# A change to a kernel

A Trainium2 kernel in raw Bass. Each change is traced through the code before it is run; then its result is given, and at the end why.

## The inputs

From the reference program:

~~~python
kernel_name = 'mk_flamingo_gated_d4_seqx_r8_5b54b5'
~~~

The reference program's inputs, by name, type and shape:

~~~text
x: float32 [32, 128, 128]
ctx_2048: float32 [32, 128, 256]
itok_Bx1_68_817: int32 [32, 1]
mask_BxS2_ik0: int32 [32, 128]
mask_BxS2_if0: int32 [32, 128]
g_xattn: float32 [4]
g_ffn: float32 [4]
L0_xattn_b: float32 [128]
L0_ffn_w1_w: float32 [512, 128]
L0_ffn_w1_s: float32 [512]
L0_ffn_w2_w: float32 [512, 128]
L0_ffn_w2_s: float32 [512]
L0_ffn_h1_w: float32 [512, 512]
L0_ffn_h1_s: float32 [512]
L0_ffn_h2_w: float32 [512, 512]
L0_ffn_h2_s: float32 [512]
L0_ffn_w3_w: float32 [128, 512]
L0_ffn_w3_s: float32 [128]
L1_xattn_w_qkv: float32 [384, 128]
L1_xattn_w_proj: float32 [128, 128]
L1_xattn_b_proj: float32 [128]
L1_ffn_g1: float32 [128]
L1_ffn_g2: float32 [128]
L1_ffn_w_down: float32 [128, 64]
L1_ffn_wq: float32 [64, 64]
L1_ffn_wk: float32 [64, 64]
L1_ffn_wv: float32 [64, 64]
L1_ffn_w_up: float32 [64, 128]
L1_ffn_router_w: float32 [128, 8]
L1_ffn_w1: float32 [8, 128, 256]
L1_ffn_w2: float32 [8, 256, 128]
L1_ffn_w3: float32 [8, 128, 256]
L2_xattn_b: float32 [1]
L2_ffn_gamma: float32 [128]
L2_ffn_beta: float32 [128]
L2_ffn_Wg: float32 [8, 128]
L2_ffn_bg: float32 [8]
L2_ffn_W1: float32 [8, 512, 128]
L2_ffn_b1: float32 [8, 512]
L2_ffn_W2: float32 [8, 128, 512]
L2_ffn_b2: float32 [8, 128]
L3_xattn_W_in: float32 [128, 128]
L3_xattn_b_in: float32 [128]
L3_xattn_g_res: float32 [128]
L3_xattn_g_init: float32 [256]
L3_ffn_w_gate: float32 [512, 128]
L3_ffn_w_up: float32 [512, 128]
L3_ffn_w_down: float32 [128, 512]
~~~

## The kernel

This version passes the check below. Parts that the changes do not touch are left out, as marked.

~~~python
from contextlib import ExitStack
import numpy as np
import concourse.bass as bass
from concourse import mybir
F32 = mybir.dt.float32
BF16 = mybir.dt.bfloat16
I32 = mybir.dt.int32
U32 = mybir.dt.uint32
F32R = mybir.dt.float32r
ALU = mybir.AluOpType
ACT = mybir.ActivationFunctionType
AX = mybir.AxisListType
B, S, D = 32, 128, 128
NP = B // 2
NG = B // 4
# ... lines 16 to 18 left out
BLK = 256
HALF = B * S // 2
ROWS = HALF + BLK
FULL = 2 * HALF // BLK
NBLK = FULL + 8
# ... lines 24 to 32 left out
def const_block():
# ... lines 34 to 63 left out
    put("blocks", np.broadcast_to(np.arange(NBLK, dtype=f)[None, :], (128, NBLK)))
# ... lines 65 to 72 left out
LANDING = {"xs": 2800, "x": 20000, "cst": 8000, "v": 6800, "cx": 5000, "moe": 9000, "k8": 5000, "q8": 5000, "ks": 5000, "scatter": 3500, "gy": 3500, "zero": 60000}
def reckon(s):
    k = s.kind
    A = s.get("A")
    f = {
# ... lines 78 to 86 left out
        "scores": lambda: (("pe", 230 + (220 if A.bias_i is not None or A.causal else 0)), ("dve", 720)),
        "max_parts": lambda: (("dve", 1050),),
        "max_rows": lambda: (("pe", 130), ("act", 290), ("sp", 1800)),
        "weights": lambda: (("pe", 230 + (220 if A.causal else 0)), ("act", 640 if A.bias_i is None else 720)),
        "sums": lambda: (("pe", 560 * len(s.blocks)),),
# ... lines 92 to 101 left out
        "vs_ones": lambda: (("pool", 6000 if s.q is None else 1550),),
# ... lines 103 to 159 left out
class Plan:
    def __init__(self):
# ... lines 162 to 171 left out
        self.end = 0
# ... lines 173 to 186 left out
    def do(self, kind, **fields):
        s = Step(kind=kind, **fields)
        self.steps.append(s)
        chain = reckon(s)
# ... lines 191 to 193 left out
        if chain[0][0] != "pe":
            need += [u.full for u in uses if u.full and u.full not in self.fresh]
        t = self.ready(need)
        for e, ns in chain:
            times[e] = self.clock[e] = t = max(self.clock[e], t + 100) + ns
        self.first, self.end = chain[0][0], t
        outs = [*self.fresh, *([s.done] if "done" in s else []), *[u.drained for u in uses if u.by in times]]
        for c in outs:
            if c:
                self.at[c] = self.landing(c[0]) + t if c[0].startswith("dma") else times.get(self.by.get(c[0]), t) + (150 if self.by.get(c[0]) == "pe" else 0)
# ... lines 204 to 206 left out
    def inc(self, eng, name):
# ... lines 208 to 210 left out
        self.at[c] = self.end
# ... lines 212 to 214 left out
    def dma(self, name, n=1):
        self.count[name] = self.count.get(name, 0) + 16 * n
        c = (name, self.count[name])
        self.at[c] = self.end + self.landing(name)
        self.fresh.append(c)
        self.made.append(c)
        return c
# ... lines 222 to 224 left out
        before = (f"free{bank}", n) if n else None
# ... lines 226 to 229 left out
    def now(self):
        return tuple(self.last[n] for n in ("pe", "dve", "act", "pool") if self.last[n])
# ... lines 232 to 236 left out
class Engine:
    def __init__(self, handle, sems, chain):
        self.e = handle
        self.sems = sems
        self.chain = chain
# ... lines 242 to 252 left out
    def step(self, ins):
        ins.then_inc(self.sems[self.chain], 1)
        self.n += 1
        return (self.chain, self.n)
# ... lines 257 to 259 left out
class Memory:
    def __init__(self, nc, ctx, io):
# ... lines 262 to 266 left out
        self.cst = sb("cst", [128, sum(w for _, w in CST.values())])
        self.X = sb("X", [128, B, D])
# ... lines 269 to 274 left out
        self.U = sb("U", [128, B, D])
# ... lines 276 to 289 left out
        self.cols = sb("cols", [128, sum(w for _, w in COLS)])
# ... lines 291 to 329 left out
        self.pidx = sb("pidx", [128, 2, 2, 32], I32)
# ... lines 331 to 357 left out
        def scratch(name, n=128):
            return nc.dram_tensor(name, [NP, 6, n, 256], BF16, kind="Internal").ap()
        self.scratch = {n: scratch(n) for n in ("sc_k", "sc_q0", "sc_q1", "sc_q3", "sc_s")}
        self.scratch |= {n: scratch(n, 64) for n in ("sc_f0", "sc_f1")}
        self.tok_rows = nc.dram_tensor("tok_rows", [SPARE + 8 * BLK, 128], F32, kind="Internal").ap()
        self.y_rows = [[nc.dram_tensor(f"y_rows{i}{h}", [NBLK * BLK, 128], F32, kind="Internal").ap() for h in range(2)] for i in range(2)]
# ... lines 364 to 366 left out
        self.buf = [[self.block_buffers(self.CF, 2048, self.CF[:, 5120:6144], 512), self.block_buffers(self.KF, 0, self.KF[:, 3072:4096], 512)],
                    [self.block_buffers(self.CF, 0, HBF[:, 0:2048], 1024)] * 2]
        self.buf[0][0].work, self.buf[0][1].work = self.CF[:, 5120:6144], self.KF[:, 3072:4096]
        self.buf[1][0].work = HBF[:, 3072:4096]
# ... lines 371 to 382 left out
        self.xf3 = [F[:, o:o + 512] for F, o, *_ in lanes]
        self.hT = [F[:, o + 512:o + 1024] for F, o, *_ in lanes]
        self.qn = [a[:, 0:256].bitcast(BF16) for a in self.hT]
        self.qT = [a[:, 256:512].bitcast(BF16) for a in self.hT]
        self.H = [[F[:, o + 512 * j:o + 512 * j + 512] for j in range(4)] for _, _, F, o, _, _ in lanes]
        self.q2 = [F[:, o:o + 1024].bitcast(BF16).rearrange("p (k w) -> p k w", k=4) for _, _, _, _, F, o in lanes]
# ... lines 389 to 394 left out
    def block_buffers(self, F, o, h, n):
        at_ = lambda first, w, k: [F[:, o + first + w * i:o + first + w * i + w] for i in range(k)]
        return Step(wc=at_(0, 512, 2), xs=at_(1024, 256, 3), xT=at_(1792, 256, 2), ys=at_(2304, 256, 3), h=[h[:, n * i:n * i + n] for i in range(2)])
# ... lines 398 to 407 left out
class Attention:
    def __init__(self, name, H, dh, vd, ctx_kb, self_kb, gi, bias_i=None, causal=False, base=0):
        self.name, self.H, self.dh, self.vd, self.gi = name, H, dh, vd, gi
        self.ctx, self.own, self.bias_i, self.causal, self.base = ctx_kb, self_kb, bias_i, causal, base
        self.R = 48 // H
        self.slots, self.side, self.every = 8, 2, 2
# ... lines 414 to 418 left out
    def at(self, p):
        return (p + self.base) % self.R
def make_plan():
    P = Plan()
    do, inc, dma, use, now = P.do, P.inc, P.dma, P.use, P.now
    side = []
# ... lines 425 to 429 left out
    def soon(fn, need=(), rank=2, tag=None, unit=None):
        at_ = next((i for i, x in enumerate(side) if x.rank > rank), len(side))
        side.insert(at_, Step(fn=fn, need=need, rank=rank, tag=tag, unit=(unit or fn).__qualname__))
    def run(x):
        side.remove(x)
# ... lines 435 to 438 left out
    def flush(tag):
        while any(x.tag == tag for x in side):
            run(next(x for x in side if x.tag == tag))
# ... lines 442 to 451 left out
    def run_side(n, rank=3):
        for k in range(n):
            x = next((x for x in side if x.rank <= rank and can(x)), None)
            if x is None:
# ... lines 456 to 458 left out
    def drain(done):
        while not done():
            if not run_side(1):
                t = min(max(P.ready(x.need() if callable(x.need) else x.need), P.clock["pe"] + 50) for x in side)
                P.idle(t)
# ... lines 464 to 472 left out
    def misc():
# ... lines 474 to 476 left out
    def chain(fns, rank=2, tag=None):
        def part(i):
            return fns[i] if isinstance(fns[i], tuple) else (fns[i], None)
        def go(i):
            P.made = []
            if part(i)[0]() is False:
                soon(lambda: go(i), later(), rank, tag)
            elif i + 1 < len(fns):
                fn, need = part(i + 1)
                soon(lambda: go(i + 1), tuple(P.made) if need is None else need, rank, tag, fn)
            else:
                fns.append(None)
        soon(lambda: go(0), part(0)[1] or (), rank, tag, part(0)[0])
    def add(line, fns, rank=2):
        if not line or line[-1] is None:
            line[:] = fns
            chain(line, rank)
# ... lines 494 to 514 left out
    def xs(b0, n):
# ... lines 516 to 518 left out
    def k_load(p):
        do("k_load", p=p, free=sp_free[p % 2])
        k_raw[p] = dma(f"dma_k{p % 2}")
    cut = (0, 4, 16, 32)
    def x_load(i):
        do("x_load", i=i, lo=cut[i], hi=cut[i + 1])
        t = dma(f"dma_x{i}")
# ... lines 526 to 530 left out
    t_cst = dma("dma_cst")
    k_load(1)
    do("ints_load")
    t_i = dma("dma_ints", 3)
# ... lines 535 to 537 left out
    t_g = dma("dma_g", 2)
    t_cols = dma("dma_cols")
    t_row1 = dma("dma_row1")
    t_w = {}
    def load_weights():
        do("weights_load")
        t_w["big"] = dma("dma_big", len(BIG))
        t_w["small"] = dma("dma_small", len(SMALL))
# ... lines 546 to 554 left out
    do("setup", cst=t_cst, ints=t_i, g=t_g, cols=t_cols, uses=biasu)
# ... lines 556 to 564 left out
    def norm_out(s, dst, free=None, done="normed", second=None, by="dve"):
        t = inc(by, f"{done}_{by}")
# ... lines 567 to 570 left out
    def transposed(k, n, need, free, scale=None, who=None):
        u = use(misc(), "act")
# ... lines 573 to 583 left out
    def store(parts, dests, p):
        c, t = parts
        n = sum(3 for _ in dests)
        comp_free[c] = dma(f"dma_comp{c}", n)
        do("parts_store", comp=c, need=t, dests=dests, p=p)
        return comp_free[c]
    def load_rows(A, tile, name, sc, p, need):
        n = 2 if A.dh == 16 else 1
        do("rows_load", A=A, tile=tile, name=name, sc=sc, p=p, need=need)
        return dma(f"dma_{name}{A.at(p)}", n)
    def load_v(p):
        k = p % 3
        do("v_load", p=p, k=k, free=vr_free[k])
        return dma(f"dma_v{k}")
# ... lines 598 to 608 left out
    def attention(A, prep, finish, may=lambda p, what: True, hold={}):
        H, n_s, n_st, lag = A.H, A.n_s, A.n_st, A.lag
        prepped, ready_m, wait_pv, got, coming = {}, {}, [], {}, {}
# ... lines 612 to 625 left out
        def m_turn(b, t):
            p, k = b // 2, b % 4
            u = use(misc(), "act")
            do("max_rows", A=A, b=b, k=k, need=t, use=u, free=mT_free[k], rows=prepped[p]["qk"], const=t_const)
            mcb_free[k] = u.full
            mT_free[k] = ready_m[b] = dma(f"dma_m{k}", 3)
        def st_unit(b, i):
# ... lines 633 to 641 left out
            if b2 == 1 and i == n_st - 1:
# ... lines 643 to 646 left out
                if A.own:
                    ks_free[A.at(p)] = u.full
            return (b, G, kb, slot, u.drained)
        def pv_unit(unit):
# ... lines 651 to 658 left out
            blocks = got.pop((b, G))
# ... lines 660 to 663 left out
            ts = [inc("pe", "summed") for _ in blocks]
            do("sums", A=A, b=b, G=G, blocks=[x[:2] for x in blocks], exps=tuple(x[2] for x in blocks), v=tuple(prepped[p]["v"]),
               free=pv_use[b].before if G == 0 else None)
            for (_, s, _), t in zip(blocks, ts):
                pt_free[s] = t
            if G == H // 4 - 1:
                if b2 == 1:
# ... lines 671 to 673 left out
                    if A.own:
# ... lines 675 to 677 left out
        def pv_turn(b, te):
            k = b % 2
            flush(("o", b - 1))
            u = use(misc(), "dve")
# ... lines 682 to 716 left out
        def loaded(p):
            if p - 1 in coming:
                loaded(p - 1)
# ... lines 720 to 725 left out
        def begin():
# ... lines 727 to 729 left out
        def go(hook=lambda t: None):
            drain(lambda: all(p in prepped for p in ahead))
# ... lines 732 to 734 left out
            for tstep in range(B + lag):
                hook(tstep)
                tasks = []
                if tstep < B:
# ... lines 739 to 741 left out
                order = sorted(((i + 0.5) / len(g), gi, f) for gi, g in enumerate(tasks) for i, f in enumerate(g))
# ... lines 743 to 746 left out
                for _, _, f in order:
                    r = f()
                    if r is not None:
# ... lines 750 to 753 left out
                    run_side(A.side, 2)
# ... lines 755 to 757 left out
                for pp in range(NP):
                    if load_step[pp] == tstep:
                        loaded(pp)
# ... lines 761 to 763 left out
            for b in (B - 2, B - 1):
                while any(x.tag == ("o", b) for x in side):
                    fill(next(x.need for x in side if x.tag == ("o", b)))
                    run(next(x for x in side if x.tag == ("o", b)))
        return begin, go, st_done, pv_done
    def prep_ctx(A, sc, first, given=lambda p: None):
        def prep(p):
            k = p % 2
            got = {}
            def n1():
                given(p)
                got["s"] = norm_in(("X", 2 * p), 2, xs(2 * p, 2), by="act")
            def n2():
# ... lines 777 to 790 left out
            return [n1, n2, *([lambda: k_split(p)] if first else []), qT, parts, keep, loads]
# ... lines 792 to 798 left out
    def finish_mm(n, wname, end):
        def finish(b, k, t):
            def turn():
                u = use(misc(), "act")
                do("o_turn", n=n, k=k, need=t, use=u, free=oT_free[k])
                rec_free[k] = u.full
                def mul():
                    u2 = use(misc(), "dve")
                    do("o_project", n=n, k=k, weight=wname, need=(u.drained, t_w["small"]), use=u2)
                    oT_free[k] = u2.full
                    end(b, k, u2)
# ... lines 810 to 814 left out
    AF = Attention("af", 16, 4, 4, 0, 1, None, causal=True, base=1)
    A2 = Attention("a2", 8, 16, 16, 1, 0, 2, bias_i=1)
    soon(load_weights, (), 1)
    begin0, run0, *_ = attention(A0, prep_ctx(A0, "sc_q0", True), finish_add(0))
# ... lines 819 to 826 left out
    def prep_x1(p):
        k = p % 2
        got = {}
        def n1():
            got["s"] = norm_in(("X", 2 * p), 2, xs(2 * p, 2), by="act")
        def n2():
            got["n"] = norm_out(got["s"], ("xn", k), xn_free[k], by="act")
        def n3():
            got["T"] = transposed(k, 2, got["n"], xT_free[k])
        def qk():
            ta = inc("act", "x1_q")
            u = use(misc(), "act")
# ... lines 839 to 847 left out
        def vv():
            u = use(misc(), "act")
# ... lines 850 to 858 left out
        return [n1, n2, n3, qk, parts, vv, keep, keep2, loads]
# ... lines 860 to 868 left out
    def ffn0():
        start_w = [tuple(pt_free), ()]
        now0 = now()
# ... lines 872 to 879 left out
        def n_(g):
            s = norm_in(("X", 4 * g), 4, (xs(4 * g, 4), fr["nf"]))
# ... lines 882 to 920 left out
        def add(g):
            u = use(bank(), "dve")
            do("f0_add", g=g, use=u, need=yt[g], x=xs(4 * g, 4))
# ... lines 924 to 934 left out
        for g in range(NG):
            if g + 2 < NG:
                n_(g + 2)
            if g + 1 < NG:
# ... lines 939 to 944 left out
            if g + 2 < NG:
                t_(g + 2)
            if g + 1 < NG:
                mix1(g + 1)
            down(g)
        add(NG - 1)
        end = now()
        pt_free[:] = [end] * 8
        q8_free[2], k8_free[2], ks_free[2] = inc("pool", "clear_pool"), inc("pool", "clear_pool"), inc("pool", "clear_pool")
        do("slot2_clear", need=end)
    t_zero = dma("dma_zero", 17)
    ffn0()
    pe_after_ffn0 = P.last["pe"]
    def prep_f1(p):
        k = p % 2
        got = {}
        def n1():
            got["s"] = norm_in(("X", 2 * p), 2, xs(2 * p, 2), twice="second")
        def n2():
# ... lines 964 to 966 left out
        def n3():
            got["n"] = norm_out(got["s"], ("xn", k), xn_free[k], second=(("U", 2 * p), got["u"]), by="act")
        def n4():
            got["T"] = transposed(k, 2, got["n"], xT_free[k], scale="g1")
        def cc():
            u = use(misc(), "act")
# ... lines 973 to 975 left out
        def qk():
            u = use(misc(), "dve")
# ... lines 978 to 983 left out
        def vv():
# ... lines 985 to 987 left out
            u = use(misc(), "act")
# ... lines 989 to 991 left out
        def loads():
            need = ks_free[AF.at(p)]
            if p < 3:
                do("ks_zero", A=AF, p=p, need=need)
                dma(f"dma_ks{AF.at(p)}")
# ... lines 997 to 999 left out
        return [n1, n2, n3, n4, cc, qk, parts, vv, keep, loads]
    def experts_of(i, **fields):
        return Step(i=i, placed=0, scatters=[0, 0], scattered=[None] * 2, sorted=[None] * 2, xf_free=[None] * 2, t_free=[None] * 2, stored=[None] * 2, loaded=[None] * 2, done=[None] * 2, **fields)
    E1 = experts_of(0, gi=5, chunks=2, xf=(("HB", 6), ("HB", 7)), t=(0, 1), weight="router_w", scale="g2", bcol=None, plus=None)
    E2 = experts_of(1, gi=6, chunks=4, xf=(("AT", 0), ("sp32", 0)), t=(2, 3), weight="WgT", scale="gamma", bcol="beta", plus=1e-8)
    def sorted_front(E, g):
        got, b0, k, h = {}, 4 * g, g % 2, g // 4
        def n0():
            got["s"] = norm_in(("X", b0), 4, xs(b0, 4), twice="second", by="act")
        def n1():
# ... lines 1010 to 1015 left out
        def n2():
            got["n"] = norm_out(got["s"], E.xf[k], (E.xf_free[k], E.begin), second=(("U", b0), got["u"]) if E.i else None, by="act")
        def n3():
            u = use(misc(), "act")
            do("gate_turn", g=g, xf=E.xf[k], t=E.t[k], use=u, need=got["n"], scale=E.scale, bcol=E.bcol, free=(E.t_free[k], E.begin))
            got["T"], got["turned"] = u.drained, u.full
        def n4():
            u = use(misc(), "dve")
# ... lines 1024 to 1026 left out
        def n5():
# ... lines 1028 to 1030 left out
        def n6():
# ... lines 1032 to 1035 left out
        def n8():
            u = use(misc(), "dve")
# ... lines 1038 to 1040 left out
        def base():
            d = inc("dve", "x")
            do("x_base", g=g, gi=E.gi, need=(xs(b0, 4), us(b0, 4), t_tg), done=d)
            for j in range(4):
                x_done[b0 + j] = d
        def n9(j):
            do("scatter", g=g, i=E.i, xf=E.xf[k], j=j, need=(got["n"], got["p"], t_zero, E1.loaded[h] if E.i else None))
            E.scattered[k] = dma(f"dma_scatter{k}", 2)
            if j < 3:
                return
            E.xf_free[k] = E.scattered[k], got["turned"]
            E.scatters[h] += 1
# ... lines 1053 to 1059 stand in the diff
        c = Step()
        def table():
            c.tab, c.idx = inc("dve", "block_table"), inc("dve", "y_index")
            do("block_table", i=E.i, h=h, need=(E.sorted[h], start), done=c.tab)
            do("y_index", i=E.i, h=h, done=c.idx)
# ... lines 1065 to 1071 stand in the diff
        def first(n):
            if n:
                load(n + 1)
            if n < NBLK:
                u = use(bank(), "act")
                do("block_turn", i=E.i, h=h, j=n, use=u, need=(loaded[n], start), free=up_full.get(n - 2))
                t_full[n], turned[n] = u.full, u.drained
                w_ready[n] = inc("act", "block_w")
                do("block_weights", i=E.i, h=h, j=n, need=(c.tab, t_w), free=up_full.get(n - 2), done=w_ready[n])
        def second(n):
            if 0 <= n - 1 < NBLK:
                j = n - 1
                who = "dve" if E.i == 0 else "act"
                ua, ub = use(bank(), who), use(bank(), who)
                t = inc("act", "block_tanh") if E.i == 0 else None
                do("block_up", i=E.i, h=h, j=j, ua=ua, ub=ub, need=(turned[j], w_ready[j]), tanh=t, h_free=(down_full.get(j - 2), c.idx))
                up_full[j] = ub.full
                h_done[j] = ub.drained
                if E.i == 0:
                    do("block_gate", i=E.i, h=h, j=j, ua=ua, ub=ub, tanh=t)
            if 0 <= n - 2 < NBLK:
                j = n - 2
                u = use(bank(), "act" if E.i == 0 else "dve")
# ... lines 1095 to 1101 stand in the diff
                E.done[h] = (*E.stored[h], down_full[NBLK - 1])
        return [(table, lambda: E.sorted[h]), loads, *[u for n in range(NBLK + 2) for u in (
            (lambda n=n: first(n), lambda n=n: loaded.get(n, ())),
            (lambda n=n: second(n), lambda n=n: (turned.get(n - 1, ()), w_ready.get(n - 1, ()), h_done.get(n - 2, ()))))]]
    fronts = [[], []]
    gy_free = [[None] * 8, [None] * 16]
    def gy_at(i, b):
        return b - 16 if i and b >= 16 else b % 8
    def fetch(E, b, free):
        k = gy_at(E.i, b)
        do("fetch", i=E.i, b=b, k=k, need=E.stored[b // 16], free=(free, gy_free[E.i][k]))
        return dma(f"dma_gy{E.i}{k}", 2)
# ... lines 1114 to 1118 left out
    def end_f1(b, k, u):
        do("f1_end", b=b, k=k, use=u, need=u_done[b])
        u_done[b] = u.drained
        if b % 4 == 3:
            add(fronts[b // 4 % 2], sorted_front(E1, b // 4))
    may = lambda p, what: 13 + p in st_x1 if what == "loads" else what != "vv" or 12 + p in pv_x1
    AF.slots = 6
    begin_f1, run_f1, *_ = attention(AF, prep_f1, finish_mm(64, "w_up", end_f1), may=may)
    run_x1(lambda t: begin_f1() if t == 28 else None)
    t_2 = {}
    do("moe1_load", need=pe_after_ffn0)
    t_m = dma("dma_moe1", 2)
    E1.begin = now()
# ... lines 1132 to 1144 stand in the diff
            add(fronts[b // 4 % 2], sorted_front(E2, b // 4))
# ... lines 1146 to 1152 stand in the diff
            return None
        if E1.stored[b // 16] is None or b - 8 >= added1[0]:
            return False
        got1[b] = fetch(E1, b, after_f1)
        return None
    def add1(b):
        if b < added1[0]:
            return None
        if b not in got1:
            return False
        combine(E1, b, got1[b])
        added1[0] += 1
        return None
    def given2(p):
        for b in range(added1[0], 2 * p + 2):
            fetch1(b)
            add1(b)
    do("moe2_small_load")
    t_2["bg"] = dma("dma_bg")
    do("k8_ones", need=E1.done[0])
    k8_ones = inc("act", "clear_act"), inc("pool", "clear_pool")
    q8_free[:] = [after_f1] * 6
# ... lines 1175 to 1183 stand in the diff
            drain(lambda: E1.stored[1] is not None)
# ... lines 1185 to 1195 stand in the diff
        def lane(k, w):
            free.update({f"{n}{k}": w for n in ("hT", "xf", "qn", "sil0", "sil1", "sc")})
            free.update({(n, k, j): w for n in ("h", "q2") for j in range(4)})
        lane(0, w)
        lane(1, w)
        def w0():
            do("q_load", need=w)
            tok["w"] = dma("dma_q", 3)
            tok["row0"] = dma("dma_bin")
            tok["row1"] = dma("dma_ginit")
            tok["const"] = inc("dve", "q_const")
        def m0():
            u = use(misc(), "dve")
# ... lines 1209 to 1215 left out
        def w2():
            u = use(misc(), "dve")
# ... lines 1218 to 1224 left out
        setup = [w0, m0, w1, w2, lambda: w3(0), lambda: w3(1), lambda: w3(2)]
        def context(g):
            got, c = {}, g % 2
            def c0():
                do("cx_load", g=g, c=c, free=free["cx", c])
                got["c"] = dma(f"dma_cx{c}")
            def c1():
                got["e"] = inc("dve", "ends")
                do("ends", g=g, c=c, need=(tok["bidx"], free["eb", c]), done=got["e"])
            def c2():
                u = use(misc(), "dve")
                do("end_marks", g=g, c=c, use=u, need=(got["e"], tok["const"]))
                free["eb", c] = u.full
                got["bm"] = u.drained
            def c3():
                got["s"] = norm_in(("CX", c), 4, got["c"], rms=True, by="act")
            def c4():
                u = use(misc(), "dve")
                got["gm"] = inc("dve", "picks")
                do("picks", g=g, c=c, use=u, need=got["bm"], free=free["gm", c], done=got["gm"])
            def c5():
                t = norm_out(got["s"], ("UP", c), free["up", c], by="act")
                free["cx", c] = t
                got["u"] = inc("dve", "up_scaled")
                do("up_scale", c=c, need=(t, tok["row1"]), done=got["u"])
            def c6():
                u = use(misc(), "act")
                do("depool", c=c, use=u, need=got["u"], free=free["dd", c])
                free["up", c] = u.full
                got["d"] = u.drained
            def c7():
                u = use(misc(), "dve")
                do("pick_rows", g=g, c=c, use=u, need=(got["gm"], got["d"]), free=tok["row0"])
                free["dd", c] = free["gm", c] = u.full
                tok["r", g] = u.drained
            return [c0, c1, c2, c3, c4, c5, c6, c7]
        def own(g):
# ... lines 1262 to 1265 left out
            def x0():
                got["s"] = norm_in(("X", b0), 4, xs(b0, 4), twice="both", by="act")
            def x1():
                got["x"] = norm_out(got["s"], ("xf3", k), free[f("xf")], by="act")
            def x3():
                u = use(misc(), "act")
                do("x3_turn", k=k, use=u, need=got["x"], free=free[f("hT")])
                free[f("xf")], got["h"] = u.full, u.drained
            def x4():
                if ("r", g) not in tok:
                    return False
                u = use(misc(), "dve")
                d = inc("dve", "x")
                do("x3_add", g=g, k=k, use=u, need=(got["h"], t_w["small"]), r=tok["r", g], x=(xs(b0, 4), t_tg), done=d)
# ... lines 1280 to 1282 left out
            def f0():
                got["s"] = norm_in(("X", b0), 4, xs(b0, 4), by="act")
            def f1():
# ... lines 1286 to 1294 left out
            def f3():
                u = use(misc(), "act")
                do("quant_turn", k=k, use=u, need=got["q"], free=None)
                got["qT"] = u.drained
            def up(j):
                sl = f(f"sil{j % 2}")
                ua, ub = use(misc(), "act" if silu else "dve"), use(misc(), "dve")
# ... lines 1302 to 1315 left out
            def turn(j):
                u = use(misc(), "act")
                do("h_turn", k=k, j=j, use=u, need=got["q2", j])
                free["q2", k, j], got["T", j] = u.full, u.drained
            def down(j):
                u = use(misc(), "dve")
                b = b0 + j
                do("q_down", k=k, j=j, b=b, use=u, need=got["T", j], so=(got["so"], x_done[b]))
                free["h", k, j] = u.full
                x_done[b] = u.drained
                if j == 3:
                    free[f("sc")] = u.drained
                    do("out_store", g=g, need=(u.drained, xs(b0, 4)))
                    dma("dma_out")
            def step(f, j):
                return lambda: f(j)
            units = [x0, x1, x3, x4, f0, f1, f2, f3, *[(step(up, j), lambda: got["qT"]) for j in range(4)], (scales, lambda: got["m"]),
                     *[(step(quant, j), lambda: got["qs"]) for j in range(4)]]
            for what, j in ((turn, 0), (turn, 1), (down, 0), (turn, 2), (down, 1), (turn, 3), (down, 2), (down, 3)):
# ... lines 1335 to 1341 stand in the diff
        k = gy_at(1, b)
        if any(gy_at(1, c) == k and c not in added2 for c in range(b)):
            return False
        got2[b] = fetch(E2, b, after_a2)
        return None
    def add2(b):
        if b not in got2:
            return False
        combine(E2, b, got2[b])
# ... lines 1351 to 1356 stand in the diff
            lane(3, E2.done[1])
        chain([(lambda b=b: fetch2(b), ()) for b in range(16 * h, 16 * h + 16)], 1 + h)
# ... lines 1359 to 1368 stand in the diff
    return P
def view(m, what):
    name, i, *rest = what if isinstance(what, tuple) else (what, 0)
    n = rest[0] if rest else 512
    if name in ("WBr", "CFr", "KFr", "QFr"):
        return {"WBr": m.WBr, "CFr": m.CFr, "KFr": m.KFr, "QFr": m.QFr}[name][:, i:i + n]
    if name in ("WB", "CF", "KF", "QF"):
        return {"WB": m.WB, "CF": m.CF, "KF": m.KF, "QF": m.QF}[name][:, i:i + n]
    if name in ("sp32", "xT"):
        return {"sp32": m.sp32, "xT": m.xT}[name][:, i, 0:256]
    if name == "AT":
# ... lines 1380 to 1404 left out
def tensor_program(pe, plan, m):
# ... lines 1406 to 1414 left out
    def turn(u, src, n, need, ident, out=None):
        pe.wait_ge(need, u.before)
        o = PSB[u.bank] if out is None else out
# ... lines 1418 to 1420 left out
    def setup(s):
# ... lines 1422 to 1430 left out
    def scores(s):
        A, p, b2 = s.A, s.b // 2, s.b % 2
        tiles = [m.K8] * A.ctx + [m.KS] * A.own
        out = PSB[s.use.bank]
        extra = A.bias_i is not None or A.causal
# ... lines 1436 to 1444 left out
        if A.bias_i is not None:
# ... lines 1446 to 1454 left out
    def weights(s):
        A, p, b2 = s.A, s.b // 2, s.b % 2
        tile = ([m.K8] * A.ctx + [m.KS] * A.own)[s.kb]
# ... lines 1458 to 1467 left out
    def sums(s):
        A, p, b2 = s.A, s.b // 2, s.b % 2
        vts = [m.VA] * A.ctx + [m.VS] * A.own
        pe.wait_ge(s.exps, s.v, s.free)
        for kb, slot in s.blocks:
# ... lines 1473 to 1556 left out
    def block_turn(s):
        turn(s.use, m.buf[s.i][s.h].xs[s.j % 3], 2, s.need, C("ident"))
    def block_up(s):
        B_ = m.buf[s.i][s.h]
# ... lines 1561 to 1567 left out
    def block_down(s):
        o, h = PSB[s.use.bank], m.buf[s.i][s.h].h[s.j % 2]
        _, w, n = m.experts[s.i]
# ... lines 1571 to 1627 left out
    run_program(plan, dict(
        setup=setup, transpose_x=transpose_x, scores=scores, max_rows=max_rows, weights=weights, sums=sums, sums_turn=sums_turn, x1_qk=x1_qk,
# ... lines 1630 to 1633 left out
def run_program(plan, units):
    for s in plan.steps:
        part = units.get(s.kind)
        if part is not None:
# ... lines 1638 to 1655 left out
def vector_program(v, plan, m, cu):
    PSB, C, col, tg = m.PSB, m.C, m.col, m.tg
    e = v.e
    def setup(s):
# ... lines 1660 to 1763 left out
        v.done(e.scalar_tensor_tensor(out=m.X[:, s.b, :], in0=m.otmp[:, s.k, :], scalar=tg[:, s.gi:s.gi + 1], in1=m.X[:, s.b, :],
                                      op0=ALU.mult, op1=ALU.add), s.done)
# ... lines 1766 to 1770 left out
        v.done(e.scalar_tensor_tensor(out=m.X[:, s.b, :], in0=a, scalar=tg[:, 1:2], in1=m.X[:, s.b, :], op0=ALU.mult, op1=ALU.add), s.done)
# ... lines 1772 to 1781 left out
        v.done(e.scalar_tensor_tensor(out=m.space[s.k][:, s.m, :], in0=PSB[s.ub.bank], scalar=col("w2_s", s.m), in1=m.AT[:, s.a, :],
                                      op0=ALU.mult, op1=ALU.mult), s.ub.drained)
# ... lines 1784 to 1800 left out
    def gate_logits(s):
        L, V, E, ix = m.LG[:, s.g % 2, :, 0:8], m.LG[:, s.g % 2, :, 8:16], m.EG[:, s.g % 2], m.ix[:, s.g % 2]
        P3 = PSB[s.use.bank][:, 0:32].rearrange("p (b e) -> p b e", b=4)
        v.wait_ge(s.use.full, s.free, s.plus)
        if s.plus is None:
# ... lines 1806 to 1816 left out
    def gate_pick(s):
        bs = slice(4 * s.g, 4 * s.g + 4)
        E, ix, s0, s1 = m.EG[:, s.g % 2], m.ix[:, s.g % 2], m.small[:, 0, bs], m.small[:, 1, bs]
        M, ek = m.pick, m.ek[:, s.i, :, bs]
        v.wait_ge((v.chain, v.n), s.need)
# ... lines 1822 to 1824 left out
        number = C("blocks")[:, 0:8].unsqueeze(1).unsqueeze(1).broadcast_to([128, 2, 4, 8])
# ... lines 1826 to 1847 left out
    def block_table(s):
        work = m.buf[s.i][s.h].work if s.i == 0 else m.buf[1][0].work
# ... lines 1850 to 1855 left out
        j_ = C("blocks")[0:1, :]
# ... lines 1857 to 1859 left out
        v.wait_ge(v.step(e.tensor_scalar(F(0), F(0), 1.0 / BLK, 0.5 - 0.5 / BLK, ALU.mult, ALU.add)))
# ... lines 1861 to 1867 left out
        v.wait_ge(v.step(e.scalar_tensor_tensor(out=F(3), in0=F(1), scalar=-float(BLK), in1=first, op0=ALU.mult, op1=ALU.add)))
# ... lines 1869 to 1874 left out
        v.wait_ge(v.step(e.tensor_scalar(f(7), j_, float(BLK), None, ALU.mult)))
        v.wait_ge(v.step(e.tensor_scalar(f(5), f(5), 1.0 - (SPARE - BLK * FULL), None, ALU.add)))
        v.wait_ge(v.step(e.tensor_scalar(f(6), f(4), 7.5, None, ALU.is_lt)))
        v.wait_ge(v.step(e.tensor_tensor(f(5), f(5), f(6), ALU.mult)))
        v.wait_ge(v.step(e.tensor_scalar(f(5), f(5), float(SPARE - BLK * FULL), None, ALU.add)))
# ... lines 1880 to 1884 left out
    def y_index(s):
        work = m.buf[s.i][s.h].work if s.i == 0 else m.buf[1][0].work
        ek, pi = (a[:, s.i, :, 16 * s.h:16 * s.h + 16] for a in (m.ek, m.pidx))
        at_, wide_ = work[:, 576:608].rearrange("p (k b) -> p k b", k=2), work[:, 608:864].rearrange("p (k b e) -> p k b e", k=2, e=8)
        n8 = lambda a: a.unsqueeze(1).unsqueeze(1).broadcast_to([128, 2, 16, 8])
        v.wait_ge(v.step(e.tensor_copy(at_, pi)))
        v.wait_ge(v.step(e.tensor_tensor(wide_, ek.unsqueeze(3).broadcast_to([128, 2, 16, 8]), n8(C("blocks")[:, 0:8]), ALU.is_equal)))
        v.wait_ge(v.step(e.tensor_tensor(wide_, wide_, n8(work[:, 3 * NBLK:3 * NBLK + 8]), ALU.mult)))
# ... lines 1893 to 1895 left out
    def block_gate(s):
        h = m.buf[s.i][s.h].h[s.j % 2]
# ... lines 1898 to 1901 left out
    def block_down(s):
        if s.i == 0:
            return
        y, o = m.buf[s.i][s.h].ys[s.j % 3], PSB[s.use.bank][:, 0:256]
# ... lines 1906 to 1920 left out
        v.done(e.scalar_tensor_tensor(out=x, in0=u, scalar=tg[:, s.gi:s.gi + 1], in1=x, op0=ALU.mult, op1=ALU.add), s.done)
# ... lines 1922 to 1972 left out
        v.done(e.scalar_tensor_tensor(out=x, in0=m.RR(s.g), scalar=tg[:, 3:4], in1=x, op0=ALU.mult, op1=ALU.add), s.done)
# ... lines 1974 to 2015 left out
        v.done(e.scalar_tensor_tensor(out=x, in0=PSB[s.use.bank][:, 0:128], scalar=m.sc[:, s.k, s.j, 6:7], in1=x, op0=ALU.mult, op1=ALU.add),
               s.use.drained)
    run_program(plan, dict(
        setup=setup, norm_in=norm_in, norm_out=norm_out, split=split, v_copy=v_copy, scores=scores, max_parts=max_parts, sums_clear=sums_clear,
# ... lines 2020 to 2024 left out
def scalar_program(a, plan, m):
    PSB, C, col = m.PSB, m.C, m.col
    act = a.e.activation
    def setup(s):
# ... lines 2029 to 2051 left out
    def transpose_x(s):
        a.wait_ge(s.use.full, s.free, s.cols)
        scale = 1.0 if s.scale is None else col(s.scale) if isinstance(s.scale, str) else s.scale
# ... lines 2055 to 2060 left out
    def weights(s):
# ... lines 2062 to 2064 left out
        if A.bias_i is not None:
# ... lines 2066 to 2103 left out
    def gate_turn(s):
        a.wait_ge(s.use.full, s.free)
        f, bz = (ACT.Copy, 0.0) if s.bcol is None else (ACT.Identity, col(s.bcol))
        a.done(act(m.t_buf[s.t], PSB[s.use.bank].rearrange("p (a b) -> p a b", a=2), f, bias=bz, scale=col(s.scale)), s.use.drained)
    def gate_exp(s):
        E = m.EG[:, s.g % 2]
# ... lines 2110 to 2113 left out
    def block_turn(s):
        x, o = m.buf[s.i][s.h].xT[s.j % 2], PSB[s.use.bank][:, 0:256]
# ... lines 2116 to 2121 left out
    def block_weights(s):
        a.wait_ge(s.need, s.free)
        at_ = table(s, 1, 7 * 512)
        a.done(act(m.buf[s.i][s.h].wc[s.j % 2], m.experts[s.i][0][:, bass.ds(at_, 512)], ACT.Copy, scale=0.5 if s.i == 0 else 1.0), s.done)
    def block_up(s):
        h = m.buf[s.i][s.h].h[s.j % 2]
# ... lines 2128 to 2139 left out
    def block_down(s):
        if s.i == 0:
            a.wait_ge(s.use.full, s.free)
            a.done(act(m.buf[0][s.h].ys[s.j % 3], PSB[s.use.bank][:, 0:256], ACT.Copy, scale=2.0), s.use.drained)
# ... lines 2144 to 2147 left out
    def zero_rows(s):
        zero = m.io["zero"].rearrange("a b -> (a b)")
        for r in range(17):
            rows, n = m.tok_rows[ROWS * r:ROWS * (r + 1) if r < 16 else SPARE + 8 * BLK, :], 9216 if r < 16 else 8192
# ... lines 2152 to 2158 left out
        a.done(act(m.hT[s.k], PSB[s.use.bank], ACT.Copy, scale=col("g_res")), s.use.drained)
# ... lines 2160 to 2165 left out
        a.done(act(m.qn[s.k], m.xf3[s.k], ACT.Identity, bias=m.magic[:, 1:2]), s.done)
# ... lines 2167 to 2179 left out
    run_program(plan, dict(
        setup=setup, norm_out=norm_out, transpose_x=transpose_x, max_rows=max_rows, weights=weights, sums_copy=sums_copy, x1_qk=x1_qk, x1_v=v_out, f1_v=v_out,
# ... lines 2182 to 2184 left out
def pool_program(g, plan, m):
    C, e = m.C, g.e
    before = [None]
    def step(ins):
        before[0] = g.step(ins)
    def done(ins, count):
        before[0] = g.done(ins, count)
# ... lines 2192 to 2203 left out
    def setup(s):
# ... lines 2205 to 2211 left out
    def vs_ones(s):
        g.wait_ge(before[0], s.need)
        done(e.memset(m.VS[:, :, :] if s.q is None else m.VS[:, s.q, :], 1.0), count())
# ... lines 2215 to 2231 left out
    def fetch(s):
        g.wait_ge(s.need, s.free)
        for k in range(2):
            e.indirect_dma_start(m.gy[s.i][s.k][:, 128 * k:128 * k + 128], None, m.y_rows[s.i][s.b // 16],
# ... lines 2236 to 2289 left out
    run_program(plan, dict(setup=setup, ks_clear=ks_clear, vs_ones=vs_ones, va_ones=va_ones, slot2_clear=slot2_clear, k8_ones=k8_ones,
                           norm_in=norm_in, split=split, scatter=scatter, fetch=fetch))
def sync_program(sp, plan, m, out):
    io, S_ = m.io, sp.sems
    def load(name, dst, src):
        sp.e.dma_start(dst, src).then_inc(S_["dma_" + name], 16)
    def k_load(s):
        p = s.p
        sp.wait_ge(s.free)
        load(f"k{p % 2}", m.sp32[:, p % 2, :], io["kT"][:, 256 * p:256 * p + 256])
    def x_load(s):
        load(f"x{s.i}", m.X[:, s.lo:s.hi, :], io["x"][s.lo:s.hi].rearrange("b t d -> t b d"))
    def cst_load(s):
        load("cst", m.cst[:, :], io["cst"])
    def ints_load(s):
        load("ints", m.ints[:, 0, :], io["seq"].rearrange("b a -> a b").broadcast_to([128, 32]))
        load("ints", m.ints[:, 1, :], io["maskT"])
        load("ints", m.ints[:, 2, :], io["lensT"])
    def gates_load(s):
        load("g", m.graw[:, 0:4], io["g_xattn"].rearrange("(a n) -> a n", a=1).broadcast_to([128, 4]))
        load("g", m.graw[:, 4:8], io["g_ffn"].rearrange("(a n) -> a n", a=1).broadcast_to([128, 4]))
        load("cols", m.cols[:, :], io["cols"])
        load("row1", m.rows[:, 1, :], m.row_bc("b_proj"))
    def weights_load(s):
        for name, _ in BIG:
            load("big", m.wb[name], io[name])
        for name, _, _ in SMALL:
            load("small", m.wsm[name], io[name])
    def parts_store(s):
        parts = m.comp[:, s.comp, :].rearrange("p (c t) -> p c t", c=3)
        sp.wait_ge(s.need)
        for kind, lo, n, name in s.dests:
            sc = m.scratch[name]
            for c, (at_, k) in enumerate(((0, 3), (3, 2), (5, 1))):
                src = parts[lo:lo + n, 0:k, :] if kind == "q" else parts[lo:lo + n, c:c + 1, :].broadcast_to([n, k, 256])
                load(f"comp{s.comp}", sc[s.p, at_:at_ + k].rearrange("c p t -> p c t"), src)
    def rows_load(s):
# ... lines 2327 to 2330 left out
        if A.dh == 16:
            for par in range(2):
                src = sc[p].rearrange("c (d h e) t -> (c d) h e t", d=8, e=2)[:, :, par, :]
                load(name, dst[48 * par:48 * par + 48, :].rearrange("r (h t) -> r h t", h=8), src)
        else:
            load(name, dst[0:6 * A.dh, :], sc[p].rearrange("c (d h) t -> (c d) (h t)", d=A.dh))
    def ks_zero(s):
        sp.wait_ge(s.need)
        load(f"ks{s.A.at(s.p)}", m.place(m.KS, s.A.at(s.p), 16)[24:48, :].bitcast(F32), io["zero"])
    def v_load(s):
        p = s.p
        sp.wait_ge(s.free)
        load(f"v{s.k}", m.vraw[:, s.k, :].rearrange("p (b d) -> p b d", b=2), io["ctx_2048"][2 * p:2 * p + 2, :, 128:256].rearrange("b t d -> t b d"))
    def max_rows(s):
        A, H = s.A, s.A.H
        o = 128 * (s.b % 2)
        dst = m.place(m.Q8, A.at(s.b // 2), H)[96:99, :].rearrange("c (h t) -> c h t", h=H)[:, :, o:o + 128]
        sp.wait_ge(s.use.drained, s.rows)
        for c in range(3):
            load(f"m{s.k}", dst[c:c + 1], m.mT[c * H:c * H + H, s.k, :])
    def moe1_load(s):
        sp.wait_ge(s.need)
        load("moe1", m.WB[:, 0:4096], io["m13"])
        load("moe1", m.WB[:, 4096:6144], io["m2"])
# ... lines 2355 to 2366 stand in the diff
        sp.wait_ge(s.need)
        load("moe2", m.KF[:, 0:4096], io["W1T"])
        load("moe2", m.WB[:, 0:4096], io["W2T"])
    def b2_load(s):
        sp.wait_ge(s.need)
        load("b2", m.b2bc, io["b2"].rearrange("e d -> (e d)").unsqueeze(0).broadcast_to([128, 1024]))
    def q_load(s):
        sp.wait_ge(s.need)
        for i, name in enumerate(("qg", "qu", "qd")):
            load("q", m.W3[:, i, :], io[name])
        load("bin", m.rows[:, 0, :], m.row_bc("b_in"))
        load("ginit", m.rows[:, 1, :], m.row_bc("g_init"))
    def cx_load(s):
        sp.wait_ge(s.free)
        load(f"cx{s.c}", m.CX[s.c], io["ctx_2048"][4 * s.g:4 * s.g + 4].rearrange("b t d -> t b d"))
    def out_store(s):
        sp.wait_ge(s.need)
        load("out", out[4 * s.g:4 * s.g + 4].rearrange("b t d -> t b d"), m.X[:, 4 * s.g:4 * s.g + 4, :])
    def out_wait(s):
        sp.wait_ge(("dma_out", 16 * NG))
# ... lines 2387 to 2404 left out
def layout(inputs):
# ... lines 2406 to 2412 left out
    a["kT"] = c(n["ctx_2048"][:, :, :128].transpose(2, 0, 1)[by_place(16, 8)]).reshape(128, B * S)
# ... lines 2414 to 2445 left out
    a["cols"] = c(np.concatenate([a.pop(name) for name, _ in COLS], axis=1))
    return a
def kernel(**inputs):
# ... lines 2449 to 2454 left out
    out = nc.dram_tensor("out", (B, S, D), F32, kind="ExternalOutput").ap()
# ... lines 2456 to 2458 left out
~~~

## The check

Each version is built for the chip and then run in the instruction-level simulator with its race detector on. The run must end, and the outputs must be finite and agree with the reference within bounds. A version can fail by a data race, a semaphore race, a deadlock, NaN or inf, wrong values, a read of memory that it has not written, or a refusal by the build. The simulator fills memory that was never written with NaN and refuses most reads of bytes that still belong to an earlier tile.

## Change 1, to the kernel above

~~~diff
--- before.py
+++ after.py
@@ -1053,7 +1053,7 @@
             if E.scatters[h] == 4:
                 E.sorted[h] = tuple(E.scattered), ("placed", P.count["placed"])
                 E.end(h)
-        return [*([n0] if E.i else []), n1, n2, n3, n4, n5, n6, n8, *[(lambda j=j: n9(j), lambda: got["p"]) for j in range(4)], (base, ())]
+        return [*([n0] if E.i else []), n1, n2, n3, n4, n5, n6, n8, (base, ()), *[(lambda j=j: n9(j), lambda: got["p"]) for j in range(4)]]
     def blocks(E, h, t_w, start, bank):
         loaded, turned, w_ready, up_full, stored = {}, {}, {}, {}, {}
         h_done, t_full, down_full = {}, {}, {}
@@ -1065,7 +1065,7 @@
         def load(j):
             if j < NBLK:
                 do("block_load", i=E.i, h=h, j=j, need=(c.tab, E.sorted[h], start), free=t_full.get(j - 3))
-                loaded[j] = dma(f"dma_xs{j % 3}")
+                loaded[j] = dma(f"dma_xs{h}{j % 3}")
         def loads():
             load(0)
             load(1)
@@ -1095,7 +1095,7 @@
                 do("block_down", i=E.i, h=h, j=j, use=u, need=(h_done[j], t_w), free=stored.get(j - 3), bias=t_2.get("b2"))
                 down_full[j] = u.full
                 do("block_store", i=E.i, h=h, j=j, need=u.drained)
-                stored[j] = dma(f"dma_ys{j % 3}")
+                stored[j] = dma(f"dma_ys{h}{j % 3}")
             if n == NBLK + 1:
                 E.stored[h] = (c.idx, *(stored[NBLK - 1 - i] for i in range(3)))
                 E.loaded[h] = tuple(loaded[NBLK - 1 - i] for i in range(3))
@@ -1132,13 +1132,18 @@
     for q in range(4):
         do("va_ones", q=q, need=va_free[q])
         va_free[q] = inc("pool", "clear_pool")
+    after = {}
+    def second1():
+        if "f1" not in after:
+            return False
+        chain(blocks(E1, 1, t_m, after["f1"], misc), 3)
+        return None
     def end1(h):
-        if h == 0:
-            chain(blocks(E1, 0, t_m, E1.begin, misc), 3)
+        chain([second1] if h else blocks(E1, 0, t_m, E1.begin, misc), 3)
     E1.end = end1
     run_f1()
-    drain(lambda: not side)
-    after_f1 = now()
+    after_f1 = after["f1"] = now()
+    drain(lambda: E1.done[0] and E1.sorted[1])
     def finish2(b, k, t):
         finish_add(2)(b, k, t)
         if b % 4 == 3:
@@ -1146,7 +1151,7 @@
     A2.side, A2.every = 3, 1
     may2 = lambda p, what: what != "n1" or 2 * p + 1 < added1[0]
     begin2, run2, *_ = attention(A2, prep_ctx(A2, "sc_q3", False, lambda p: given2(p)), finish2, may2, {8: 10, 9: 11})
-    E2.begin, E2.end = after_f1, lambda h: None
+    E2.begin, E2.end = after_f1, lambda h: third() if h else None
     got1, added1 = {}, [0]
     def fetch1(b):
         if b in got1:
@@ -1175,9 +1180,8 @@
     k8_free[:] = [after_f1] * 2 + [k8_ones[0]] * 2 + [k8_ones[1]] * 2
     vr_free[:] = [after_f1] * 3
     pt_free[6:8] = E1.xf_free
-    chain(blocks(E1, 1, t_m, after_f1, misc), 3)
     begin2()
-    chain([(lambda b=b: fetch1(b), lambda b=b: E1.stored[b // 16] or ()) for b in range(B)], 1)
+    chain([(lambda b=b: fetch1(b), lambda b=b: E1.stored[b // 16] or ()) for b in range(B)], 2)
     chain([(lambda b=b: add1(b), lambda b=b: got1.get(b, ())) for b in range(B)], 1)
     def more(t):
         if t == 9:
@@ -1185,11 +1189,9 @@
             do("moe2_load", need=E1.done[1])
             t_2["w"] = dma("dma_moe2", 2)
     run2(more)
-    drain(lambda: not side)
     after_a2 = now()
     do("b2_load", need=after_a2)
     t_2["b2"] = dma("dma_b2")
-    L3 = {}
     def layer3(w):
         free = {(n, c): w for n in ("cx", "up", "dd", "gm", "eb") for c in range(2)}
         tok = {}
@@ -1335,7 +1337,13 @@
                 units.append((step(what, j), lambda what=what, j=j: got["q2" if what is turn else "T", j]))
             return units
         return setup, context, own, lane
-    setup, context, own, lane = layer3(after_a2)
+    L3 = {}
+    def third():
+        L3["units"] = setup, context, *_ = layer3((now(), E2.xf_free))
+        def contexts():
+            for c in range(2):
+                chain([f for g in range(c, NG, 2) for f in context(g)], 1)
+        chain([*setup, contexts], 1)
     ring[1] = misc_turn[1] = 8
     got2, added2 = {}, set()
     def fetch2(b):
@@ -1351,6 +1359,9 @@
         added2.add(b)
         return None
     def half(h):
+        if "units" not in L3:
+            return False
+        _, _, own, lane = L3["units"]
         if h:
             gy_free[1][8:] = [E2.done[1]] * 8
             lane(2, E2.done[1])
@@ -1359,10 +1370,7 @@
         lanes = [[], []] if h == 0 else [[], [], [], []]
         for g in range(4 * h, 4 * h + 4):
             add(lanes[g % len(lanes)], [*[(lambda b=b: add2(b), lambda b=b: got2.get(b, ())) for b in range(4 * g, 4 * g + 4)], *own(g)], 1)
-    def contexts():
-        for c in range(2):
-            chain([f for g in range(c, NG, 2) for f in context(g)], 1)
-    chain([*setup, contexts], 1)
+        return None
     chain([*blocks(E2, 0, t_2["w"], after_a2, bank), lambda: half(0), *blocks(E2, 1, t_2["w"], after_a2, bank), lambda: half(1)])
     drain(lambda: not side)
     do("out_wait")
@@ -2355,12 +2363,12 @@
     def block_load(s):
         sp.wait_ge(s.need, s.free)
         at_ = sp.e.value_load(m.tab[0:1, s.h, 0, s.j:s.j + 1], min_val=0, max_val=SPARE + 7 * BLK)
-        load(f"xs{s.j % 3}", m.buf[s.i][s.h].xs[s.j % 3].rearrange("p (i d) -> p i d", i=2),
+        load(f"xs{s.h}{s.j % 3}", m.buf[s.i][s.h].xs[s.j % 3].rearrange("p (i d) -> p i d", i=2),
              m.tok_rows[bass.ds(at_, BLK), :].rearrange("(p i) d -> p i d", i=2))
     def block_store(s):
         sp.wait_ge(s.need)
         o = BLK * s.j
-        load(f"ys{s.j % 3}", m.y_rows[s.i][s.h][o:o + BLK, :].rearrange("(p i) d -> p i d", i=2), m.buf[s.i][s.h].ys[s.j % 3].rearrange("p (i d) -> p i d", i=2))
+        load(f"ys{s.h}{s.j % 3}", m.y_rows[s.i][s.h][o:o + BLK, :].rearrange("(p i) d -> p i d", i=2), m.buf[s.i][s.h].ys[s.j % 3].rearrange("p (i d) -> p i d", i=2))
     def moe2_small_load(s):
         load("bg", m.rows2[:, :], io["bg"].rearrange("(a n) -> a n", a=1).broadcast_to([128, 8]))
     def moe2_load(s):
~~~

### Trace

1. Hunks in order.
 - `sorted_front`: `(base, ())` moves ahead of the four `n9(j)` units. This touches `X` and the scatter rows.
 - `load(j)`: `dma_xs{j % 3}` becomes `dma_xs{h}{j % 3}`.
 - `stored[j]`: `dma_ys{j % 3}` becomes `dma_ys{h}{j % 3}`.
 - `end1`, `second1`, `after`: the second half of E1 starts from the sort's end. `after_f1 = now()` moves above a shorter drain.
 - `E2.end` calls `third()` for h = 1.
 - The direct `chain(blocks(E1, 1, ...))` goes, and the `fetch1` chain drops to rank 2.
 - `drain(lambda: not side)` after `run2(more)` goes, and `L3 = {}` moves.
 - `third` builds layer 3 with `w = (now(), E2.xf_free)`.
 - `half` returns False until `L3["units"]` exists, and `contexts` moves into `third`.
 - SP's `block_load` and `block_store` use the new semaphore names.

2. Semaphore names. The plan writes `dma(f"dma_xs{h}{j % 3}")`, and SP writes `load(f"xs{s.h}{s.j % 3}", ...)`, where `load` prefixes `"dma_"`. For h = 1, j = 23 both give `dma_xs12`. The `ys` pair agrees in the same way. Six names replace three in each family, so six are added. The Trainium skill's overview gives 256 semaphores per core; the full total and the declaring lines are left out.

3. Can two loads in flight share one count? NBLK = 16 + 8 = 24. Loads 0, 1 and 2 use three names. Load 3 carries `free=t_full.get(0)`, the PE turn of block 0, which waited `loaded[0]`. So load 3 on `dma_xs00` begins after load 0 landed; loads 12 and 9, and 23 and 20, behave likewise. For the stores, `block_down` j waits `stored.get(j - 3)`, so store j follows the landing of store j − 3. Closed inside one half.

4. Across halves. E1's two halves may now overlap, because `second1` needs only `after["f1"]`. With the old names, block 0 of half 1 and block 21 of half 0 would both raise `dma_xs0`; the `{h}` separates them. E1 and E2 share `dma_xs00`, but E2 loads need `start = after_a2`, which follows every E1 turn. E1's stores are waited by `fetch` through `need=E.stored[b // 16]`, and the rows it brings are combined before A2's `n1` (`may2`). Closed.

5. Do overlapping E1 halves share bytes? `buf[0][0]` is built on CF at 2048: wc 2048-3071, xs 3072-3839, xT 3840-4351, ys 4352-5119, with h and work at 5120-6143. `buf[0][1]` has the same layout on KF 0-3071, with h and work at 3072-4095. `m.tab[0:1, s.h, ...]` is indexed by half, as are `y_rows[s.i][s.h]` and the slice `16 * s.h` of `ek` and `pidx`. Disjoint on the printed lines.

6. KF also serves the self-attention that `run_f1` finishes. Half 1 carries `start = after["f1"]`, taken after `run_f1()`, so it covers the engines' last reads issued there. If `second1` runs earlier it returns False and is queued again by `chain`. `E.end(1)` fires after `E.sorted[1]` is set, so the table has a real dependency.

7. `base` before `n9`. Does the in-place write of `X` overtake a read by ACT's `norm_out`? `x_base` carries no `got["n"]`. On DVE it follows `gate_logits`, which waits `s.use.full` from PE; that path goes through `gate_turn` with `need=got["n"]`. So the ACT read is over. The scatter is handed `xf=E.xf[k]`, the normalized copy, as its source. The gain is that `E.sorted[h]` now implies that every `x_done` of the half is registered, which the shorter drain needs.

8. `after_f1` is now earlier: it no longer covers E1 fronts or half 0 blocks that are emitted in the drain. Some of its users and the waits beside them:
 - K8 slots 2 to 5 wait `k8_ones`, which has `need=E1.done[0]`; if a slot is 1024 columns, these are the CF columns of `buf[0][0]`.
 - `pt_free[6:8] = E1.xf_free` holds the scatter counts and the last `turned` of each lane, which fits `("HB", 6)` and `("HB", 7)`.
 - `k8_free[0:2]`, `vr_free` and `q8_free` keep plain `after_f1`.

9. Suspicion: could `t_buf[0]` and `t_buf[1]`, read by the gate matmuls of the last E1 groups, lie under K8 slots 0 and 1 or `vraw`? Then a load after `after_f1` could overwrite them. The placement of `t_buf` is left out. The drain to `E1.done[0]` may also leave later PE and SP waits in front, but the order depends on the planner. This stays an open risk, not a fault shown.

10. Does `third` run before Python defines it? It is called by the last `n9(3)` among groups 4 to 7. Group 7 is added by `finish2` at b = 31, in the closing loop of `run2`, and then has fourteen dependent units to go, including a scatter path. That loop ends once the `("o", 31)` units are gone, so group 7 is expected to finish in the final drain, after `third` exists. `layer3` returns four values: `setup, context, *_` unpacks them, and `half` unpacks `_, _, own, lane`. Consistent.

11. Is `w` late enough? At `third` all four groups of half 1 have scattered, so all A2 work has been emitted and `now()` holds the last PE, DVE, ACT and Pool counts. Scatter DMAs may still be reading the xf buffers; `E2.xf_free` is included, and both entries are set before `E.end(h)`. It is a list inside a tuple, and the flattening code is left out. `pt_free[6:8] = E1.xf_free` assigns its elements, so it proves nothing about lists.

12. Deadlock on the order of halves. The last chain is blocks(E2, 0), `half(0)`, blocks(E2, 1), `half(1)`. `half(0)` waits for `third`, which waits for `E2.sorted[1]`, which waits for fronts 4 to 7. Those fronts need A2's results and `E1.loaded[1]`, which is set by the time of the `more` drain at step 9. No edge returns to E2's blocks. The table of half 1 is reached only after `E2.sorted[1]`. Closed.

13. `after_a2` without the drain. E2's first blocks use CF and HBF, areas of A2 whose last engine reads `now()` covers. Fronts still pending use AT, sp32, and t 2 and 3, which were already live beside A2. `b2bc` is loaded with `need=after_a2`; its placement is left out. `half(0)` and the second half's `ys` reuse keep their former order: the xs load of half 1 sits on SP behind the last stores of half 0. The DMA page of the Trainium skill states that a later completion implies the earlier descriptor on that engine and queue has finished reading, though not writing.

14. Weighing. No printed line yields a certain fault. The riskiest new access is the reuse of memory under the earlier `after_f1`, closed in its visible parts by `need=E1.done[0]` and `pt_free[6:8] = E1.xf_free`. The residual risk is a data race through an unprinted overlay such as `t_buf`. The forecast is a pass, with a data race as the main alternative.

Verdict before the run: it passes the check (chance of passing: 63 in 100).

### Result

The version read memory that it had not written, or went out of bounds.

~~~text
RuntimeError: Attempt to read data for sbuf tensor pidx (id: 69) accessed memory that's partially uninitialized
~~~

## Trying a fix

The message names `pidx`, id 69, `[128, 2, 2, 32]`, read with part of the range unwritten. `y_index` copies 16 of its columns, the batches of four groups, for one half. In the last chain `blocks(E2, 0, ...)` starts with `table`, whose need is `lambda: E.sorted[h]`. Before `n9(3)` has run for all four groups this is None, which holds nothing back, and `table` never returns False. The removed `drain(lambda: not side)` after `run2(more)` had guaranteed the value. Likely some E2 front of groups 0 to 3 is still queued there, so DVE reads its columns before they are placed. Half 1 is held by `half(0)`, and E1 starts through `E.end`. A repair must defer the table until `E.sorted[h]` exists; a guard in `table` covers every caller without restoring the drain.

~~~diff
--- before.py
+++ after.py
@@ -1060,4 +1060,6 @@
         c = Step()
         def table():
+            if E.sorted[h] is None:
+                return False
             c.tab, c.idx = inc("dve", "block_table"), inc("dve", "y_index")
             do("block_table", i=E.i, h=h, need=(E.sorted[h], start), done=c.tab)
~~~

`chain` requeues a unit that returns False, as it does for `fetch1` and `add1`, so both `block_table` and `y_index` now follow all placements and scatters of their half. The E2 fronts do not depend on its blocks, so no cycle appears. The guard adds no count and no space. Remaining risks are the left-out placement of fronts that overlap the block buffers, the turn of banks, and the earlier `after_f1`, any of which the first fault may have hidden. Chance of passing: 66 in 100.

The patched version passed the check.

The run confirms that the guard suffices: `pidx` is no longer read before it is written, and no second fault shows in the simulator; the patched version was not run on a chip. It cures the order and keeps the shorter drains, giving up only a table emitted ahead of its sort. That None holds nothing back was a guess at left-out planner lines. The run bears it out, because the guard changes something only where `table` is called while `E.sorted[h]` is None. Which E2 front was late is still not shown. No other printed place needs the guard.

## Why change 1 failed

A planner token can order a unit only once its producer has been emitted. The rule comes from the code: `E.sorted` starts as `[None] * 2`, and a None names no count. With it, `need=(E.sorted[h], start)` carries no sort or scatter count either; the guard restores those waits too. Before the change, the full drain after `run2(more)` protected these lines. By the code a chip would be harmed (not run): the table would use incomplete placements, and `y_index` would run before the late group's rows are placed.

The trace in hindsight. Step 12 closed the chain with "The table of half 1 is reached only after `E2.sorted[1]`", which holds, but never asked the same of half 0, the first unit of that chain. The warning stood in print: the neighbouring chain writes `E1.stored[b // 16] or ()` and `fetch1` returns False when stored is None, while `table` had neither an early return nor a test.

Step 13 treated the lost drain as a question of buffers, speaking of "Fronts still pending" without asking whether groups 0 to 3 could be among them. Whether any lag behind depends on planner lines left out, so the risk was visible rather than certain. Step 14 consequently ranked the wrong risk, memory overlays; the patched version passed with those untouched. Step 10 also miscounted, without effect on the result: an E2 front has thirteen units (`n0` to `n6` and `n8`, `base`, and four `n9`), not fourteen.

To carry over. When a planner change removes or shortens a drain, check each later unit whose dependency token may still be None. An absent token gives no wait, so the producer must be emitted first by some other means: a drain, a place behind the producer in the same chain, a start from the producer's callback, or a test in the unit itself.
